# A small filler write added to the GpSimd gather loop of both edge phases, with a one-element SBUF scratch cell

A Trainium2 kernel in raw Bass, reviewed for correctness before it was run.

## The reference

~~~python
import numpy as np
import jax
import jax.numpy as jnp
def _softmax(x, axis=-1):
    return jax.nn.softmax(x, axis=axis)
def _gelu(x):
    return jax.nn.gelu(x, approximate=True)
def _silu(x):
    return jax.nn.silu(x)
def _sigmoid(x):
    return jax.nn.sigmoid(x)
def _layernorm(x, axis=-1, eps=1e-05):
    m = jnp.mean(x, axis=axis, keepdims=True)
    v = jnp.var(x, axis=axis, keepdims=True)
    return (x - m) / jnp.sqrt(v + eps)
def _scatter_add(tgt, idx, src, axis=0):
    return tgt.at[idx].add(src)
def _segment_sum(src, seg, n):
    return jax.ops.segment_sum(src, seg, n)
kernel_name = 'mk_gnn_preln_d2_gnn_r8_a16708'
def setup_inputs(seed: int=0):
    np.random.seed(seed)
    _w = jnp.asarray
    def _rec_inputs():
        import jax
        import jax.numpy as jnp
        _gk = jax.random.key(seed)
        x = -0.0003713 + 1 * jax.random.normal(jax.random.fold_in(_gk, 1), (12500, 256), jnp.float32)
        src = jax.random.randint(jax.random.fold_in(_gk, 2), (200000,), 0, 12500, jnp.int32)
        dst = jax.random.randint(jax.random.fold_in(_gk, 3), (200000,), 0, 12500, jnp.int32)
        _o = jnp.argsort(dst, stable=True)
        src = src[_o]
        dst = dst[_o]
        edge_weight1 = 0.000937891 + 0.999965 * jax.random.normal(jax.random.fold_in(_gk, 12), (200000, 1), jnp.float32)
        return (x, src, dst, edge_weight1)
    x, src, dst, edge_weight1 = _rec_inputs()
    def _L0_gnn_setup():
        import jax, jax.numpy as jnp
        import numpy as np
        DIM = 256
        H = 8
        HD = DIM // H
        N = 6250
        E = 100000
        FFN = 4 * DIM
        EPS = 1e-05
        def layer_norm(x, g, b):
            mu = jnp.mean(x, axis=-1, keepdims=True)
            var = jnp.mean((x - mu) ** 2, axis=-1, keepdims=True)
            return (x - mu) * jax.lax.rsqrt(var + EPS) * g + b
        def _mhsa(h, edge_bias, src, dst, Wq, Wk, Wv, Wp, bp):
            n = h.shape[0]
            Q = (h @ Wq).reshape(n, H, HD)
            K = (h @ Wk).reshape(n, H, HD)
            V = (h @ Wv).reshape(n, H, HD)
            score = jnp.einsum('ehd,ehd->eh', K[src], Q[dst]) / np.sqrt(HD) + edge_bias
            m = jax.ops.segment_max(score, dst, num_segments=n)
            ex = jnp.exp(score - m[dst])
            denom = jax.ops.segment_sum(ex, dst, num_segments=n)
            attn = ex / denom[dst]
            out = jax.ops.segment_sum(attn[:, :, None] * V[src], dst, num_segments=n)
            return out.reshape(n, DIM) @ Wp + bp
        key = jax.random.key(seed)
        ks = jax.random.split(key, 16)
        s = 1.0 / np.sqrt(DIM)
        inp = {'h': jax.random.normal(ks[0], (N, DIM), jnp.float32), 'edge_bias': jax.random.normal(ks[1], (E, 1), jnp.float32), 'src': jax.random.randint(ks[2], (E,), 0, N, jnp.int32), 'dst': jax.random.randint(ks[3], (E,), 0, N, jnp.int32), 'Wq': jax.random.normal(ks[4], (DIM, DIM), jnp.float32) * s, 'Wk': jax.random.normal(ks[5], (DIM, DIM), jnp.float32) * s, 'Wv': jax.random.normal(ks[6], (DIM, DIM), jnp.float32) * s, 'Wp': jax.random.normal(ks[7], (DIM, DIM), jnp.float32) * s, 'bp': jnp.zeros((DIM,), jnp.float32), 'ln1_g': jnp.ones((DIM,), jnp.float32), 'ln1_b': jnp.zeros((DIM,), jnp.float32), 'ln2_g': jnp.ones((DIM,), jnp.float32), 'ln2_b': jnp.zeros((DIM,), jnp.float32), 'W1': jax.random.normal(ks[8], (DIM, FFN), jnp.float32) * s, 'b1': jnp.zeros((FFN,), jnp.float32), 'W2': jax.random.normal(ks[9], (FFN, DIM), jnp.float32) * (1.0 / np.sqrt(FFN)), 'b2': jnp.zeros((DIM,), jnp.float32)}
        return inp
    _L0_gnn_all = _L0_gnn_setup()
    _L0_gnn_in = {k: v for k, v in _L0_gnn_all.items() if k in ('Wq', 'Wk', 'Wv', 'Wp', 'bp', 'ln1_g', 'ln1_b', 'ln2_g', 'ln2_b', 'W1', 'b1', 'W2', 'b2')}
    del _L0_gnn_all
    def _L1_gnn_setup():
        import jax, jax.numpy as jnp
        import numpy as np
        N_NODES = 6250
        N_EDGES = 100000
        IN_DIM = 256
        OUT_DIM = 32
        NUM_HEADS = 8
        key = jax.random.key(seed)
        ks = jax.random.split(key, 9)
        h = jax.random.normal(ks[0], (N_NODES, IN_DIM), dtype=jnp.float32)
        src = jax.random.randint(ks[1], (N_EDGES,), 0, N_NODES, dtype=jnp.int32)
        dst = jax.random.randint(ks[2], (N_EDGES,), 0, N_NODES, dtype=jnp.int32)
        s = 1.0 / np.sqrt(IN_DIM)
        W_lin = jax.random.uniform(ks[3], (IN_DIM, IN_DIM), jnp.float32, -s, s)
        b_lin = jax.random.uniform(ks[4], (IN_DIM,), jnp.float32, -s, s)
        W_gat = jax.random.normal(ks[5], (IN_DIM, NUM_HEADS * OUT_DIM), dtype=jnp.float32) * s
        attn_l = jax.random.normal(ks[6], (NUM_HEADS, OUT_DIM), dtype=jnp.float32) * 0.1
        attn_r = jax.random.normal(ks[7], (NUM_HEADS, OUT_DIM), dtype=jnp.float32) * 0.1
        gat_bias = jnp.zeros((NUM_HEADS * OUT_DIM,), dtype=jnp.float32)
        return {'h': h, 'src': src, 'dst': dst, 'W_lin': W_lin, 'b_lin': b_lin, 'W_gat': W_gat, 'attn_l': attn_l, 'attn_r': attn_r, 'gat_bias': gat_bias}
    _L1_gnn_all = _L1_gnn_setup()
    _L1_gnn_in = {k: v for k, v in _L1_gnn_all.items() if k in ('W_lin', 'b_lin', 'W_gat', 'attn_l', 'attn_r', 'gat_bias')}
    del _L1_gnn_all
    return {'x': x, 'src': src, 'dst': dst, 'edge_weight1': edge_weight1, 'L0_gnn_Wq': _L0_gnn_in['Wq'], 'L0_gnn_Wk': _L0_gnn_in['Wk'], 'L0_gnn_Wv': _L0_gnn_in['Wv'], 'L0_gnn_Wp': _L0_gnn_in['Wp'], 'L0_gnn_bp': _L0_gnn_in['bp'], 'L0_gnn_ln1_g': _L0_gnn_in['ln1_g'], 'L0_gnn_ln1_b': _L0_gnn_in['ln1_b'], 'L0_gnn_ln2_g': _L0_gnn_in['ln2_g'], 'L0_gnn_ln2_b': _L0_gnn_in['ln2_b'], 'L0_gnn_W1': _L0_gnn_in['W1'], 'L0_gnn_b1': _L0_gnn_in['b1'], 'L0_gnn_W2': _L0_gnn_in['W2'], 'L0_gnn_b2': _L0_gnn_in['b2'], 'L1_gnn_W_lin': _L1_gnn_in['W_lin'], 'L1_gnn_b_lin': _L1_gnn_in['b_lin'], 'L1_gnn_W_gat': _L1_gnn_in['W_gat'], 'L1_gnn_attn_l': _L1_gnn_in['attn_l'], 'L1_gnn_attn_r': _L1_gnn_in['attn_r'], 'L1_gnn_gat_bias': _L1_gnn_in['gat_bias']}
def reference(x, src, dst, edge_weight1, L0_gnn_Wq, L0_gnn_Wk, L0_gnn_Wv, L0_gnn_Wp, L0_gnn_bp, L0_gnn_ln1_g, L0_gnn_ln1_b, L0_gnn_ln2_g, L0_gnn_ln2_b, L0_gnn_W1, L0_gnn_b1, L0_gnn_W2, L0_gnn_b2, L1_gnn_W_lin, L1_gnn_b_lin, L1_gnn_W_gat, L1_gnn_attn_l, L1_gnn_attn_r, L1_gnn_gat_bias):
    import jax
    import jax.numpy as jnp
    def _L0_gnn_ref(h, edge_bias, src, dst, Wq, Wk, Wv, Wp, bp, ln1_g, ln1_b, ln2_g, ln2_b, W1, b1, W2, b2):
        import jax, jax.numpy as jnp
        import numpy as np
        DIM = 256
        H = 8
        HD = DIM // H
        N = 6250
        E = 100000
        FFN = 4 * DIM
        EPS = 1e-05
        def layer_norm(x, g, b):
            mu = jnp.mean(x, axis=-1, keepdims=True)
            var = jnp.mean((x - mu) ** 2, axis=-1, keepdims=True)
            return (x - mu) * jax.lax.rsqrt(var + EPS) * g + b
        def _mhsa(h, edge_bias, src, dst, Wq, Wk, Wv, Wp, bp):
            n = h.shape[0]
            Q = (h @ Wq).reshape(n, H, HD)
            K = (h @ Wk).reshape(n, H, HD)
            V = (h @ Wv).reshape(n, H, HD)
            score = jnp.einsum('ehd,ehd->eh', K[src], Q[dst]) / np.sqrt(HD) + edge_bias
            m = jax.ops.segment_max(score, dst, num_segments=n)
            ex = jnp.exp(score - m[dst])
            denom = jax.ops.segment_sum(ex, dst, num_segments=n)
            attn = ex / denom[dst]
            out = jax.ops.segment_sum(attn[:, :, None] * V[src], dst, num_segments=n)
            return out.reshape(n, DIM) @ Wp + bp
        attn_out = _mhsa(h, edge_bias, src, dst, Wq, Wk, Wv, Wp, bp)
        h1 = layer_norm(h + attn_out, ln1_g, ln1_b)
        ffn_out = jax.nn.gelu(h1 @ W1 + b1, approximate=False) @ W2 + b2
        return layer_norm(h1 + ffn_out, ln2_g, ln2_b)
    def _L1_gnn_ref(h, src, dst, W_lin, b_lin, W_gat, attn_l, attn_r, gat_bias):
        import jax, jax.numpy as jnp
        import numpy as np
        N_NODES = 6250
        N_EDGES = 100000
        IN_DIM = 256
        OUT_DIM = 32
        NUM_HEADS = 8
        N = h.shape[0]
        h = h @ W_lin + b_lin
        h_in = h
        feat = (h @ W_gat).reshape(N, NUM_HEADS, OUT_DIM)
        el = jnp.sum(feat * attn_l, axis=-1)
        er = jnp.sum(feat * attn_r, axis=-1)
        e = jax.nn.leaky_relu(el[src] + er[dst], 0.2)
        m = jax.ops.segment_max(e, dst, num_segments=N)
        m = jnp.where(jnp.isfinite(m), m, 0.0)
        e = jnp.exp(e - m[dst])
        s = jax.ops.segment_sum(e, dst, num_segments=N)
        a = e / s[dst]
        msg = feat[src] * a[:, :, None]
        out = jax.ops.segment_sum(msg, dst, num_segments=N)
        out = out.reshape(N, NUM_HEADS * OUT_DIM) + gat_bias
        out = jax.nn.leaky_relu(out, 0.01)
        return h_in + out
    h = jnp.maximum(_layernorm(x, axis=-1), 0.0)
    x = x + _L0_gnn_ref(h, edge_weight1, src, dst, L0_gnn_Wq, L0_gnn_Wk, L0_gnn_Wv, L0_gnn_Wp, L0_gnn_bp, L0_gnn_ln1_g, L0_gnn_ln1_b, L0_gnn_ln2_g, L0_gnn_ln2_b, L0_gnn_W1, L0_gnn_b1, L0_gnn_W2, L0_gnn_b2)
    h = jnp.maximum(_layernorm(x, axis=-1), 0.0)
    x = x + _L1_gnn_ref(h, src, dst, L1_gnn_W_lin, L1_gnn_b_lin, L1_gnn_W_gat, L1_gnn_attn_l, L1_gnn_attn_r, L1_gnn_gat_bias)
    return x
_drawn_inputs = setup_inputs
def setup_inputs(seed=0):
    import zlib
    import numpy as np
    out = dict(_drawn_inputs(seed))
    spreads = {'L0_gnn_bp': (0.0, 0.1),
     'L0_gnn_ln1_g': (1.0, 0.2),
     'L0_gnn_ln1_b': (0.0, 0.1),
     'L0_gnn_ln2_g': (1.0, 0.2),
     'L0_gnn_ln2_b': (0.0, 0.1),
     'L0_gnn_b1': (0.0, 0.1),
     'L0_gnn_b2': (0.0, 0.1),
     'L1_gnn_gat_bias': (0.0, 0.1)}
    factors = {'L1_gnn_attn_l': 7.546, 'L1_gnn_attn_r': 28.486}
    for name, (base, spread) in spreads.items():
        noise = np.random.default_rng([zlib.crc32(name.encode()), seed]).standard_normal(out[name].shape)
        drawn = base * np.exp(spread * noise) if base else spread * noise
        out[name] = jnp.asarray(drawn.astype(out[name].dtype))
    for name, factor in factors.items():
        out[name] = (out[name] * factor).astype(out[name].dtype)
    return out
~~~

## The kernel before

This version passed the check below.

Parts that the change does not touch are left out, as marked.

~~~python
from contextlib import ExitStack
import concourse.bass as bass
from concourse import mybir
F32 = mybir.dt.float32
I32 = mybir.dt.int32
ALU = mybir.AluOpType
ACT = mybir.ActivationFunctionType
AXX = mybir.AxisListType.X
P = 128
N, D, H, E = 12500, 256, 8, 200000
HD = D // H
FFN = 4 * D
FC = FFN // P
NT = -(-N // P)
NPAD = NT * P
SPAN = 2 * P
NSPAN = -(-E // SPAN)
ST = 8
CH = 2 * ST
RW = CH + 1
NB = -(-(NSPAN + NT) // ST)
NS = NB * ST
LC = -(-NSPAN // P)
HV = H * (HD + 1)
KVW = D + HV
FTW = HV + H
BIG = 1.0e30
EPS = 1e-5
NOWHERE = 1 << 20
RING = (2, 4)
FR = 6
assert NB % 2 == 0 and NB >= 6 and NS > NSPAN + NT - 1
class Chain:
    def __init__(self, eng, sem, per):
        self.eng, self.sem, self.per, self.k, self.n = eng, sem, per, 0, 0
    def start(self, n):
        self.k, self.n = 0, n
    def did(self, ins):
        ins.then_inc(self.sem, 1)
        self.k += 1
    def sync(self):
        self.eng.wait_ge(self.sem, self.n * self.per + self.k)
    def seq(self, ins):
        self.did(ins)
        self.sync()
    def end(self):
        assert self.k == self.per, (self.k, self.per)
class Blk:
    def __init__(self, n, layer):
        self.n, self.layer, self.c = n, layer, n + layer * NB
        self.par, self.quad, self.half = n % 2, n % 4, n // 2
        self.slot, self.glap = n % RING[layer], n // RING[layer]
        self.live = 0 <= n < NB
    def on(self, k):
        return Blk(self.n + k, self.layer)
def step_at(B, s):
    return B.on(s // ST), s % ST
def tiles(eng, turn):
    def at(t, quad, lap):
        turn(t, [(quad - k) % 4 for k in range(3)], [lap - (quad < k) for k in range(3)])
    for t in range(8):
        at(t, t % 4, t // 4)
    with eng.Fori(2, NT // 4) as i:
        for quad in range(4):
            at(4 * i + quad, quad, i)
    for t in range(NT // 4 * 4, NT + 2):
        at(t, t % 4, t // 4)
def m_turns(eng, turn):
    for t in range(6):
        turn(t)
    with eng.Fori(6, NT) as t:
        turn(t)
    for t in range(NT, NT + 4):
        turn(t)
def on(k, t):
    return not isinstance(t, int) or k <= t < NT + k
def wait(eng, sem, count):
    if isinstance(count, int) and count <= 0:
        return
    eng.wait_ge(sem, count)
def build(nc, x, last, edges, Wq, Wk, Wv, Wp, bp, g1, b1n, g2, b2n, W1, b1, W2, b2,
          Wl, bl, Wg, al, ar, gb, out):
    ctx = ExitStack()
    with ctx:
        def sb(name, shape, dt=F32):
            return ctx.enter_context(nc.sbuf_tensor(name, shape, dt))
        def sem(name):
            return ctx.enter_context(nc.semaphore(name))
        def dram(name, shape):
            return nc.dram_tensor(name, shape, F32, kind="Internal").ap()
        kv_tab = dram("kv_tab", (NPAD, KVW))
        q_tab = dram("q_tab", (NPAD, D))
        h_tab = dram("h_tab", (NPAD, D))
        ft_tab = dram("ft_tab", (NPAD, FTW))
        xh_tab = dram("xh_tab", (NPAD, D))
        sums = dram("sums", (NS * P, HV))
        ident = sb("ident", [P, P])
        ones = sb("ones", [P, P])
        lane = sb("lane", [P, P])
        steps = sb("steps", [P, NS])
        spanid = sb("spanid", [P, LC])
        tile_of = sb("tile_of", [P, NS])
        same = sb("same", [P, NS])
        tile_row = sb("tile_row", [1, NS], I32)
        endstep = sb("endstep", [1, NT], I32)
        endf = sb("endf", [1, NT])
        endq = sb("endq", [1, NT], I32)
        last_i = sb("last_i", [P, LC], I32)
        last_t = sb("last_t", [P, LC], I32)
        last_f = sb("last_f", [P, LC])
        last_s = sb("last_s", [P, LC])
        mhalf = sb("mhalf", [P, 1])
        GW = max(RING[0] * CH * KVW, RING[1] * CH * FTW)
        Gf = sb("Gf", [P, GW])[:, :]
        rows = [[Gf[:, k * CH * w:(k + 1) * CH * w].rearrange("p (c w) -> p c w", c=CH) for k in range(n)]
                for n, w in ((RING[0], KVW), (RING[1], FTW))]
        srcs = sb("srcs", [P, NS, 2], I32)
        dlocs, lks, bms = [sb(n, [P, NS, 2]) for n in ("dlocs", "lks", "bms")]
        er_all = sb("er_all", [P, NT * H])
        span_row = sb("span_row", [P, LC])
        qs = sb("qs", [P, ST, D])
        oh = sb("oh", [P, 4, CH, P])
        oht = sb("oht", [P, 2, 4, P])
        oh0 = sb("oh0", [P, 2, 2])
        prod = sb("prod", [P, 2, 2, D])
        absd = sb("absd", [P, 2, 4, P])
        ev = sb("ev", [P, 4, 2, HV])
        acc = sb("acc", [P, 2, ST, HV])
        accr = sb("accr", [P, HV])
        arep = sb("arep", [P, P])
        ats = sb("ats", [P, P + 1])
        wa = sb("wa", [P, 1])
        sred = sb("sred", [P, P])
        slk = sb("slk", [P, P])
        S = sb("S", [P, P])
        scan1 = sb("scan1", [P, P])
        scan2 = sb("scan2", [P, P + 1])
        wlf = sb("wlf", [1, 3, H * RW + 1])
        U = sb("U", [1, H * RW + 1])
        Y = sb("Y", [1, H * RW + 1])
        ct = sb("ct", [1, H])
        xy = sb("xy", [1, 2, P])
        rx = sb("rx", [1, H])
        rexp = sb("rexp", [1, H])
        rm = sb("rm", [P, 2, H])
        df = sb("df", [P, P])
        ex = sb("ex", [P, 2, P])
        bank = [ctx.enter_context(nc.psum_tensor(f"bank{i}", [P, 512], F32)) for i in range(8)]
        used = [0]
        def carve(n):
            a = used[0]
            used[0] += n
            assert used[0] <= GW
            return Gf[:, a:a + n]
        st = sb("st", [P, 4, 6])
        mv = sb("mv", [P, 4, 2])
        vr = sb("vr", [P, 8])
        w_v = carve(2 * D).rearrange("p (k n) -> p k n", k=2)
        w_kq = carve(4 * D).rearrange("p (k n) -> p k n", k=2)
        xts, hts, hTs, kvos, qos, qns = [[carve(w) for _ in range(4)] for w in (D, D, D, KVW, D, D)]
        recf = carve(LC * 8 * P)
        rec = recf.rearrange("p (c f) -> p c f", c=LC)
        reci = recf.bitcast(I32).rearrange("p (c f) -> p c f", c=LC)
        used[0] = 0
        w_p = carve(2 * D).rearrange("p (k n) -> p k n", k=2)
        w_1 = carve(2 * FFN).rearrange("p (k n) -> p k n", k=2)
        w_2 = carve(FC * D).rearrange("p (k n) -> p k n", k=FC)
        w_l = carve(2 * D).rearrange("p (k n) -> p k n", k=2)
        w_ge = carve(2 * (D + 2 * H)).rearrange("p (k n) -> p k n", k=2)
        v_bp, v_g1, v_b1n, v_g2, v_b2n, v_b2, v_al, v_ar = [carve(D) for _ in range(8)]
        v_b1, v_bl = carve(FC), carve(2)
        xt, ht, xb, hb, h1b = [carve(D) for _ in range(5)]
        at_in, at, atT, den = carve(HV), carve(D), carve(D), carve(2 * H)
        y, y2, h1, h1T, gT = carve(D), carve(D), carve(D), carve(D), carve(FFN)
        z, z2, xm, h2, h2T, hlT, xh = [carve(D) for _ in range(7)]
        fo, wtmp = carve(FTW), carve(D)
        used[0] = 0
        v_gb = carve(D)
        fin_in, fin_xh = [[carve(w) for _ in range(FR)] for w in (HV, D)]
        fin_a, fin_b, fin_p, fin_n, fin_c, fin_o, fin_d = [[carve(w) for _ in range(3)] for w in (D, D, D, D, D, D, 2 * H)]
        dloc, lk, bm = [v[:, :, :].rearrange("p (b s) k -> p b (s k)", s=ST) for v in (dlocs, lks, bms)]
        ohf = oh[:, :, :, :].rearrange("p a c n -> p (a c n)")
        accf = acc[:, :, :, :].rearrange("p a s n -> p (a s n)")
        cmp_ = [(ohf if c < 4 else accf)[:, (c % 4) * NS:(c % 4 + 1) * NS] for c in range(LC)]
        dsts, prevs = [ohf[:, 4096 + k * 2 * NS:4096 + (k + 1) * 2 * NS].bitcast(I32).rearrange("p (u k) -> p u k", k=2)
                       for k in range(2)]
        mtv = ohf[:, 4096 + 2 * NS:4096 + 4 * NS].rearrange("p (u k) -> p u k", k=2)
        span_of = absd[:, :, :, :].rearrange("p a k n -> p (a k n)")[:, 0:NS]
        sel = qs[:, 0:LC, :]
        cmpe = [ev[:, :, :, :].rearrange("p a k n -> p (a k n)")[:, c * NT:(c + 1) * NT] for c in range(LC)]
        S_ = {}
        for name in """const_made gather_free stats_made setup_loaded path_dve path_pe w_loaded
            q_x0 q_x1 q_x2 q_x3 q_dve q_rstd q_relu q_tr q_hT q_mm q_ka q_st0 q_st1 q_st2 q_st3 q_vq
            rec_ld rec_f sel_made x_mm x_cp fields mask_made er_made
            m_w m_wge m_acc m_h m_x m_dve0 m_dve1 m_dve2 m_dve3 m_var1 m_var2 m_var3 m_rs1 m_rs2 m_rs3
            m_tr0 m_tr1 m_tr2 m_tr3 m_cp0 m_cp1 m_cp2 m_cp3 m_mm0 m_mm1 m_mm2 m_mm3 m_w1 m_gelu
            m_sxh m_sft m_rdacc m_fo m_xb m_hb m_h1b f_in0 f_in1 f_in2 f_in3 f_in4 f_in5 f_max f_rec f_att f_bias f_pos f_neg f_sub f_out f_st0 f_st1 f_st2""".split():
            S_[name] = sem(name)
        E_ = {}
        for name in """arep_made pat ats_made ohd oh_made oht_tr
            oht_cp oh0_made qexp prodd redd sadd smade s_tr scan_a rows_mm rows_cp row xy_cp cols_mm scan_b rx_made
            r_exp r_mm rm_made m_tr dmade ex_made ev_made agg accd resc init0 init1""".split():
            E_[name] = sem(name)
        qld = [sem(f"qld{s}") for s in range(ST)]
        acs = [[sem(f"acs{layer}{p}") for p in range(2)] for layer in range(2)]
        gat = [[[sem(f"gat{p}_{s}") for s in range(ST)] for p in range(2)],
               [[sem(f"gath{k}")] for k in range(RING[1])]]
        ROW = 4
        M0, M1, M2 = 2, 5, 8
        QN = 3
        block = ctx.enter_context(nc.Block())
        def hc(ap):
            return ap.rearrange("p (h c) -> p h c", h=H)
        def hv(ap):
            return ap.rearrange("p (h w) -> p h w", h=H)
        @block.sync
        def _(sp):
            sp.dma_start(last_i[:, :], last.rearrange("(p c) -> p c", c=LC)).then_inc(S_["setup_loaded"], 16)
            for w, src in ((w_v, Wv), (w_kq[:, :, 0:D], Wk), (w_kq[:, :, D:2 * D], Wq)):
                sp.dma_start(w, src.rearrange("(k p) n -> p k n", p=P)).then_inc(S_["w_loaded"], 16)
            for c in range(LC):
                sp.dma_start(reci[:, c, :], edges[c * P:(c + 1) * P, :]).then_inc(S_["rec_ld"], 16)
            def q_load(t, k):
                wait(sp, S_["q_dve"], QN * (t - 3))
                sp.dma_start(xts[k], x[bass.ds(t * P, P), :]).then_inc(S_[f"q_x{k}"], 16)
            def q_store(t, k):
                sp.wait_ge(S_["q_relu"], t + 1)
                sp.dma_start(h_tab[bass.ds(t * P, P), :], hts[k]).then_inc(S_[f"q_st{k}"], 16)
                sp.wait_ge(S_["q_vq"], t + 1)
                sp.wait_ge(S_["q_ka"], 2 * t + 2)
                sp.dma_start(kv_tab[bass.ds(t * P, P), :], kvos[k]).then_inc(S_[f"q_st{k}"], 16)
                sp.dma_start(q_tab[bass.ds(t * P, P), :], qos[k]).then_inc(S_[f"q_st{k}"], 16)
            def q_turn(t, k):
                if not isinstance(t, int) or t + 3 < NT:
                    q_load(t + 3, (k + 3) % 4)
                if not isinstance(t, int) or t >= 2:
                    q_store(t - 2, (k + 2) % 4)
            for t in range(3):
                q_load(t, t)
            for t in range(4):
                q_turn(t, t)
            with sp.Fori(1, (NT - 3) // 4) as i:
                for k in range(4):
                    q_turn(4 * i + k, k)
            for t in range((NT - 3) // 4 * 4, NT + 2):
                q_turn(t, t % 4)
            for k in range(4):
                sp.wait_ge(S_[f"q_st{k}"], 48 * len(range(k, NT, 4)))
            sp.wait_ge(S_["path_dve"], 1)
            def q_rows(B, s):
                t = sp.value_load(tile_row[0:1, bass.ds(B.n * ST + s, 1)], min_val=0, max_val=NT - 1)
                wait(sp, E_["qexp"], (B.c - 1) * ST + s + 1)
                sp.dma_start(qs[:, s, :], q_tab[bass.ds(t * P, P), :]).then_inc(qld[s], 16)
            def q_phase():
                for b in range(NB):
                    for s in range(ST):
                        q_rows(Blk(b, 0), s)
                for par in range(2):
                    sp.wait_ge(acs[0][par], 32 * (NB // 2))
            q_phase()
            for w, src in ((w_p, Wp), (w_1, W1), (w_2, W2), (w_l, Wl), (w_ge[:, :, 0:D], Wg)):
                sp.dma_start(w, src.rearrange("(k p) n -> p k n", p=P)).then_inc(S_["m_w"], 16)
            for v, src in ((v_bp, bp), (v_g1, g1), (v_b1n, b1n), (v_g2, g2), (v_b2n, b2n), (v_b2, b2),
                           (v_al, al), (v_ar, ar)):
                sp.dma_start(v, src.partition_broadcast(P)).then_inc(S_["m_w"], 16)
            for v, src in ((v_b1, b1), (v_bl, bl)):
                sp.dma_start(v, src.rearrange("(c p) -> p c", p=P),
                             allow_slow_non_contiguous=True).then_inc(S_["m_w"], 16)
            def m_turn(t):
                if not isinstance(t, int) or t < NT:
                    wait(sp, S_["m_rdacc"], t)
                    e = sp.value_load(endstep[0:1, bass.ds(t, 1)], min_val=0, max_val=NS * P - 4 * P + 3)
                    sp.dma_start(at_in, sums[bass.ds(e, P, step=4), :]).then_inc(S_["m_acc"], 16)
                    wait(sp, S_["m_hb"], t)
                    sp.dma_start(ht, h_tab[bass.ds(t * P, P), :]).then_inc(S_["m_h"], 16)
                if not isinstance(t, int) or 2 <= t <= NT + 1:
                    wait(sp, S_["m_xb"], t - 2)
                    sp.dma_start(xt, x[bass.ds((t - 2) * P, P), :]).then_inc(S_["m_x"], 16)
                if not isinstance(t, int) or t >= 4:
                    u = t - 4
                    sp.wait_ge(S_["m_dve3"], u + 1)
                    sp.dma_start(xh_tab[bass.ds(u * P, P), :], xh).then_inc(S_["m_sxh"], 16)
                    sp.wait_ge(S_["m_fo"], 3 * u + 3)
                    sp.dma_start(ft_tab[bass.ds(u * P, P), :], fo).then_inc(S_["m_sft"], 16)
            m_turns(sp, m_turn)
            sp.wait_ge(S_["m_sxh"], 16 * NT)
            sp.wait_ge(S_["m_sft"], 16 * NT)
            for par in range(2):
                sp.wait_ge(acs[1][par], 32 * (NB // 2))
            sp.dma_start(v_gb, gb.partition_broadcast(P)).then_inc(S_["m_w"], 16)
            def f_load(t):
                k = t % FR
                wait(sp, S_["f_sub"], t - FR + 1)
                e = sp.value_load(endstep[0:1, bass.ds(t, 1)], min_val=0, max_val=NS * P - 4 * P + 3)
                sp.dma_start(fin_in[k], sums[bass.ds(e, P, step=4), :]).then_inc(S_[f"f_in{k}"], 16)
                sp.dma_start(fin_xh[k], xh_tab[bass.ds(t * P, P), :]).then_inc(S_[f"f_in{k}"], 16)
            for t in range(NT):
                f_load(t)
            for k in range(3):
                sp.wait_ge(S_[f"f_st{k}"], 16 * len(range(k, NT, 3)))
        @block.gpsimd
        def _(pool):
            cm = S_["const_made"]
            pool.memset(ident[:, :], 0.0).then_inc(cm, 1)
            pool.memset(ones[:, :], 1.0).then_inc(cm, 1)
            pool.memset(mhalf[:, :], -0.5).then_inc(cm, 1)
            pool.wait_ge(cm, 3)
            pool.affine_select(out=ident[:, :], in_=ident[:, :], compare_op=ALU.not_equal, fill=1.0,
                               base=0, pattern=[[-1, P]], channel_multiplier=1).then_inc(cm, 1)
            pool.iota(lane[:, :], [[1, P]], base=0, channel_multiplier=0,
                      allow_small_or_imprecise_dtypes=True).then_inc(cm, 1)
            pool.iota(steps[:, :], [[1, NS]], base=0, channel_multiplier=0,
                      allow_small_or_imprecise_dtypes=True).then_inc(cm, 1)
            pool.iota(spanid[:, :], [[1, LC]], base=0, channel_multiplier=LC,
                      allow_small_or_imprecise_dtypes=True).then_inc(cm, 1)
            pool.iota(span_row[:, :], [[P, LC]], base=0, channel_multiplier=1,
                      allow_small_or_imprecise_dtypes=True).then_inc(cm, 1)
            def rstd(k, ready, n, done):
                pool.wait_ge(ready, n + 1)
                pool.tensor_tensor(vr[:, 2 * k + 1:2 * k + 2], vr[:, 2 * k:2 * k + 1], mhalf[:, :],
                                   ALU.pow).then_inc(done, 1)
            pool.wait_ge(cm, 8)
            with pool.Fori(0, NT) as t:
                rstd(0, S_["q_rstd"], 2 * t, S_["q_rstd"])
            def edge_phase(layer):
                tab = (kv_tab, ft_tab)[layer]
                ring = RING[layer]
                def turn(B):
                    if not B.live:
                        return
                    for c in range(CH):
                        if c % 2 == 0 and B.n >= ring:
                            pool.wait_ge(E_["ev_made"], (B.c - ring) * ST + c // 2 + 1)
                            pool.sem_inc(S_["gather_free"], 1)
                        elif c == 0:
                            pool.sem_inc(S_["gather_free"], 1)
                        pool.indirect_dma_start(
                            out=rows[layer][B.slot][:, c, :], out_offset=None, in_=tab,
                            in_offset=bass.IndirectOffsetOnAxis(ap=srcs[:, B.n * ST + c // 2, c % 2:c % 2 + 1], axis=0),
                        ).then_inc(gat[layer][B.slot][c // 2 if layer == 0 else 0], 16)
                for b in range(NB + 2):
                    turn(Blk(b, layer))
            pool.wait_ge(S_["x_cp"], 16)
            for k in range(4):
                pool.wait_ge(S_[f"q_st{k}"], 48 * len(range(k, NT, 4)))
            edge_phase(0)
            pool.wait_ge(S_["m_w"], 16 * 15)
            def m_turn(t):
                if on(2, t):
                    pool.wait_ge(S_["m_dve1"], M1 * (t - 2) + M1)
                    wait(pool, S_["m_dve2"], M2 * (t - 3) + 1)
                    pool.tensor_tensor(h1b, h1, v_b2, ALU.add).then_inc(S_["m_h1b"], 1)
                for k, stage in ((2, 3), (3, 3), (1, 1)):
                    if on(stage, t):
                        rstd(k, S_[f"m_var{k}"], t - stage, S_[f"m_rs{k}"])
                if on(2, t):
                    pool.wait_ge(S_["m_x"], 16 * (t - 1))
                    wait(pool, S_["m_dve2"], M2 * (t - 3) + 5)
                    pool.tensor_tensor(xb, xt, v_b2n, ALU.add).then_inc(S_["m_xb"], 1)
                if on(0, t):
                    pool.wait_ge(S_["m_h"], 16 * (t + 1))
                    wait(pool, S_["m_dve1"], M1 * (t - 1) + 1)
                    pool.tensor_tensor(hb, ht, v_bp, ALU.add).then_inc(S_["m_hb"], 1)
            m_turns(pool, m_turn)
            pool.wait_ge(S_["m_sxh"], 16 * NT)
            pool.wait_ge(S_["m_sft"], 16 * NT)
            edge_phase(1)
            pool.wait_ge(S_["m_w"], 16 * 16)
            for t in range(NT + 1):
                if t < NT:
                    pool.wait_ge(S_["f_att"], t + 1)
                    wait(pool, S_["f_neg"], t - 2)
                    pool.tensor_tensor(fin_b[t % 3], fin_a[t % 3], v_gb, ALU.add).then_inc(S_["f_bias"], 1)
                if t >= 1:
                    u = t - 1
                    pool.wait_ge(S_["f_neg"], u + 1)
                    wait(pool, S_["f_out"], u - 2)
                    pool.tensor_tensor(fin_c[u % 3], fin_xh[u % FR], fin_n[u % 3], ALU.subtract).then_inc(S_["f_sub"], 1)
        @block.scalar
        def _(act):
            def copy(o, i_, s):
                act.activation(o, i_, ACT.Copy).then_inc(s, 1)
            act.wait_ge(S_["const_made"], 8)
            def q_turn(t, slots, laps):
                a, b, c = slots
                if not isinstance(t, int) or t < NT:
                    act.wait_ge(S_["q_dve"], QN * (t + 1))
                    wait(act, S_[f"q_st{a}"], 48 * laps[0])
                    act.activation(hts[a], qns[a], ACT.Relu).then_inc(S_["q_relu"], 1)
                if not isinstance(t, int) or 1 <= t <= NT:
                    act.wait_ge(S_["q_tr"], t)
                    wait(act, S_["q_mm"], t - 4)
                    copy(hTs[b], bank[b % 2][:, 0:D], S_["q_hT"])
                if not isinstance(t, int) or t >= 2:
                    act.wait_ge(S_["q_mm"], t - 1)
                    wait(act, S_[f"q_st{c}"], 48 * laps[2])
                    copy(kvos[c][:, 0:D], bank[2 + c % 2][:, 0:D], S_["q_ka"])
                    act.activation(qos[c], bank[2 + c % 2][:, D:2 * D], ACT.Copy,
                                   scale=float(HD) ** -0.5).then_inc(S_["q_ka"], 1)
                if isinstance(t, int) and t < 8:
                    step_records(t)
            def step_records(e):
                o = (srcs, dsts, prevs, bms)[e // 2]
                act.wait_ge(S_["x_mm"], e + 1)
                copy(o[:, 0:512, e % 2], bank[6][:, :], S_["x_cp"])
                copy(o[:, 512:NS, e % 2], bank[7][:, 0:NS - 512], S_["x_cp"])
            for c in range(LC):
                act.wait_ge(S_["rec_ld"], 16 * LC)
                copy(rec[:, c, 0:6 * P], reci[:, c, 0:6 * P], S_["rec_f"])
            tiles(act, q_turn)
            def distances(B, g):
                for k in range(4):
                    act.activation(absd[:, g % 2, k, :], lane[:, :], ACT.Abs, scale=-1.0,
                                   bias=dloc[:, B.n, 4 * g + k:4 * g + k + 1]).then_inc(E_["ohd"], 1)
            def onehots(B, g):
                act.wait_ge(E_["ohd"], 16 * B.c + 4 * g + 4)
                act.activation(oh[:, B.quad, 4 * g:4 * g + 4, :].rearrange("p c n -> p (c n)"),
                               absd[:, g % 2, :, :].rearrange("p c n -> p (c n)"), ACT.Relu, scale=-1.0,
                               bias=ones[:, 0:1]).then_inc(E_["oh_made"], 1)
            def turned(B, g):
                act.wait_ge(E_["oht_tr"], B.c * 4 + g + 1)
                if g == 2:
                    act.wait_ge(E_["oh0_made"], 2 * B.c + 2)
                copy(oht[:, g % 2, :, :].rearrange("p c n -> p (c n)"), bank[g % 2][:, :], E_["oht_cp"])
            def first_node(B):
                act.wait_ge(E_["oht_cp"], B.c * 4 + 1)
                copy(oh0[:, B.par, 0:1], oht[:, 0, 0, 0:1], E_["oh0_made"])
                act.activation(oh0[:, B.par, 1:2], oht[:, 0, 0, 0:1], ACT.Identity, scale=-1.0,
                               bias=ones[:, 0:1]).then_inc(E_["oh0_made"], 1)
            def links(B):
                act.wait_ge(E_["pat"], B.c + 1)
                act.activation(ats[:, 0:P], bank[7][:, 0:P], ACT.Copy,
                               accum_out=wa[:, 0:1]).then_inc(E_["ats_made"], 1)
            def row_values(B):
                act.wait_ge(E_["rows_mm"], B.c + 1)
                copy(wlf[0:1, :, 1:].rearrange("p q (h c) -> p q h c", c=RW)[:, :, :, 0:CH],
                     bank[7][0:1, 0:3 * P].rearrange("p (q h c) -> p q h c", q=3, c=CH), E_["rows_cp"])
            def entering(B):
                act.wait_ge(E_["row"], ROW * B.c + 2)
                copy(xy[0:1, 0, :].rearrange("p (h c) -> p h c", c=CH),
                     U[0:1, 0:H * RW].rearrange("p (h c) -> p h c", c=RW)[:, :, 0:CH], E_["xy_cp"])
                copy(xy[0:1, 1, :].rearrange("p (h c) -> p h c", c=CH),
                     Y[0:1, 1:].rearrange("p (h c) -> p h c", c=RW)[:, :, 1:RW], E_["xy_cp"])
            def rescale(B):
                act.wait_ge(E_["row"], ROW * B.c + 3)
                act.activation(rx[:, :], ct[:, :], ACT.Relu).then_inc(E_["rx_made"], 1)
                act.wait_ge(E_["rx_made"], B.c + 1)
                act.activation(rexp[:, :], rx[:, :], ACT.Exp, scale=-1.0).then_inc(E_["r_exp"], 1)
            def weights(B):
                act.wait_ge(E_["dmade"], B.c + 1)
                act.activation(ex[:, B.par, :], df[:, :], ACT.Exp).then_inc(E_["ex_made"], 1)
            def sum_store(layer, B, h):
                act.wait_ge(E_["accd"], B.c * ST + 4 * h + 4)
                r = (2 * B.n + h) * 4 * P
                act.dma_start(sums[r:r + 4 * P, :].rearrange("(p j) w -> p j w", j=4),
                              acc[:, B.par, 4 * h:4 * h + 4, :]).then_inc(acs[layer][B.par], 16)
            def er_rows(B, s):
                v = act.value_load(tile_row[0:1, bass.ds(B.n * ST + s, 1)], min_val=0, max_val=NT - 1)
                act.wait_ge(E_["qexp"], (B.c - 1) * ST + s + 1)
                copy(qs[:, s, 0:H], er_all[:, bass.ds(v * H, H)], S_["er_made"])
            def edge_phase(layer):
                def turn(B):
                    A = B.on(-1)
                    for s in range(ST):
                        if s == 1 and A.live:
                            row_values(A)
                        if s == 2 and A.live:
                            rescale(A)
                        if s == 6 and B.live:
                            links(B)
                            if B.on(1).live:
                                first_node(B.on(1))
                        if s % 2 == 0:
                            C, r = step_at(B, s + 4)
                            if C.live:
                                turned(C, r // 2)
                            C, r = step_at(B, s + 6)
                            if C.live:
                                distances(C, r // 2)
                        else:
                            C, r = step_at(B, s + 5)
                            if C.live:
                                onehots(C, r // 2)
                        C, r = step_at(B, s - 14)
                        if C.live and r % 4 == 3:
                            sum_store(layer, C, r // 4)
                        if layer == 1:
                            C, r = step_at(B, s + 4)
                            if C.live:
                                er_rows(C, r)
                        if s == 1 and A.live:
                            entering(A)
                        if s == 3 and A.live:
                            weights(A)
                z = Blk(0, layer)
                if layer == 1:
                    for s in range(4):
                        er_rows(z, s)
                for g in range(3):
                    distances(z, g)
                    onehots(z, g)
                for g in range(2):
                    turned(z, g)
                first_node(z)
                for b in range(NB + 2):
                    turn(Blk(b, layer))
            act.wait_ge(S_["fields"], 5)
            edge_phase(0)
            act.wait_ge(S_["m_w"], 16 * 15)
            def m_turn(t):
                if on(2, t):
                    act.wait_ge(S_["m_tr1"], t - 1)
                    copy(h1T, bank[4][:, 0:D], S_["m_cp1"])
                if on(4, t):
                    u = t - 4
                    act.wait_ge(S_["m_mm3"], u + 1)
                    wait(act, S_["m_sft"], 16 * u)
                    copy(hv(fo[:, 0:HV])[:, :, 0:HD], hv(bank[7][:, 0:D]), S_["m_fo"])
                    copy(fo[:, HV:FTW], bank[7][:, D:D + H], S_["m_fo"])
                    copy(er_all[:, bass.ds(u * H, H)], bank[7][:, D + H:D + 2 * H], S_["m_fo"])
                if on(2, t):
                    u = t - 2
                    for f in range(FC):
                        if f % 4 == 0:
                            act.wait_ge(S_["m_w1"], 2 * u + f // 4 + 1)
                        act.activation(gT[:, f * P:(f + 1) * P], bank[2 + f // 4][:, (f % 4) * P:(f % 4 + 1) * P],
                                       ACT.Gelu, bias=v_b1[:, f:f + 1]).then_inc(S_["m_gelu"], 1)
                if on(0, t):
                    act.wait_ge(S_["m_tr0"], t + 1)
                    copy(atT, bank[4][:, 0:D], S_["m_cp0"])
                if on(3, t):
                    u = t - 3
                    act.wait_ge(S_["m_tr2"], u + 1)
                    act.activation(h2T, bank[5][:, 0:D], ACT.Relu).then_inc(S_["m_cp2"], 1)
                    act.wait_ge(S_["m_mm2"], u + 1)
                    for c in range(2):
                        act.activation(hlT[:, c * P:(c + 1) * P], bank[6][:, c * P:(c + 1) * P], ACT.Identity,
                                       bias=v_bl[:, c:c + 1]).then_inc(S_["m_cp3"], 1)
            m_turns(act, m_turn)
            edge_phase(1)
            for t in range(NT + 3):
# ... lines 542 to 552 left out
        def _(pe):
# ... lines 554 to 648 left out
            def edge_phase(layer):
                def turn(B):
                    A = B.on(-1)
# ... lines 652 to 736 left out
        def _(dve):
            V = nc.vector
# ... lines 739 to 917 left out
            def edge_phase(layer):
                def turn(B):
                    A = B.on(-1)
# ... lines 921 to 1052 left out
_W = ["L0_gnn_Wq", "L0_gnn_Wk", "L0_gnn_Wv", "L0_gnn_Wp", "L0_gnn_bp", "L0_gnn_ln1_g", "L0_gnn_ln1_b",
      "L0_gnn_ln2_g", "L0_gnn_ln2_b", "L0_gnn_W1", "L0_gnn_b1", "L0_gnn_W2", "L0_gnn_b2",
      "L1_gnn_W_lin", "L1_gnn_b_lin", "L1_gnn_W_gat", "L1_gnn_attn_l", "L1_gnn_attn_r", "L1_gnn_gat_bias"]
def kernel(**inputs):
# ... lines 1057 to 1073 left out
    args = [nc.dram_tensor(f"in_{n}", v.shape, mybir.dt.from_np(v.dtype), kind="ExternalInput").ap()
            for n, v in arrays.items()]
    o = nc.dram_tensor("out_0", (N, D), F32, kind="ExternalOutput").ap()
# ... lines 1077 to 1080 left out
~~~

## The change

The edge phases gather table rows with one indirect DMA per column, issued from the GpSimd queue, sixteen per block. The change puts a tiny engine instruction, a `memset` of a one-element `spacer` cell, after every second gather, so that the gathers of one span are set apart from those of the next. The cell carries no data, so values, semaphore counts and the gather order stay as they were.

~~~diff
--- before.py
+++ after.py
@@ -109,8 +109,9 @@
         last_t = sb("last_t", [P, LC], I32)
         last_f = sb("last_f", [P, LC])
         last_s = sb("last_s", [P, LC])
         mhalf = sb("mhalf", [P, 1])
+        spacer = sb("spacer", [1, 1])
         GW = max(RING[0] * CH * KVW, RING[1] * CH * FTW)
         Gf = sb("Gf", [P, GW])[:, :]
         rows = [[Gf[:, k * CH * w:(k + 1) * CH * w].rearrange("p (c w) -> p c w", c=CH) for k in range(n)]
                 for n, w in ((RING[0], KVW), (RING[1], FTW))]
@@ -337,8 +338,10 @@
                         pool.indirect_dma_start(
                             out=rows[layer][B.slot][:, c, :], out_offset=None, in_=tab,
                             in_offset=bass.IndirectOffsetOnAxis(ap=srcs[:, B.n * ST + c // 2, c % 2:c % 2 + 1], axis=0),
                         ).then_inc(gat[layer][B.slot][c // 2 if layer == 0 else 0], 16)
+                        if c % 2 == 1:
+                            pool.memset(spacer[:, :], 0.0)
                 for b in range(NB + 2):
                     turn(Blk(b, layer))
             pool.wait_ge(S_["x_cp"], 16)
             for k in range(4):
~~~

## The check

The check is the build for the chip, then a run in the instruction-level simulator with its race detector on. The run must end, and the outputs must be finite and agree with the reference within bounds. The ways it can end:

A. it passes
B. a data race: two accesses to the same memory (SBUF, PSUM or DRAM) that nothing orders, a PSUM bank conflict among them
C. a semaphore race: a wait that different increments can meet, or an increment or clear that is not ordered with a wait and can change what the wait sees
D. deadlock or hang: instructions wait on each other for ever, whether the build finds the cycle, the simulator stops, or the run times out
E. NaN or inf turns up in an output or on the way
F. wrong values: finite, but they differ from the reference by more than the check allows
G. a read of memory that was never written or still holds another tile's data, or an access out of bounds
H. the build refuses the kernel: no space, an operand or instruction that the hardware rules do not allow, or a check of the builder such as low-precision accumulation
I. the chip stops the program with an error

## The review, before the run

The change adds one SBUF tensor, `spacer = sb("spacer", [1, 1])`, and one GpSimd instruction, `pool.memset(spacer[:, :], 0.0)`, at odd `c` in `turn`.

**Trip counts.** NSPAN = 782 and NT = 98, so NB = 110 and NS = 880. Each live block runs `c` from 0 to 15 and issues 8 memsets. The two layers together issue 2 × 110 × 8 = 1760. `turn` returns at `if not B.live`, so the two extra trips add none.

**Space.** The SBUF tensors sum to about 206.8 KB per partition. Gf takes 69,632 B (GW = 17,408 words), `oh` 32,768, the three field arrays 21,120 and `acc` 16,896. The usable limit is about 212,992 B. One more word, even padded, fits. Later tensors may move by a few bytes, but the operands are 4-byte types and stay aligned.

**Legality.** A GpSimd memset of one fp32 on one SBUF partition is ordinary; the kernel already fills `mhalf` this way. No PSUM is touched.

**Semaphores.** The memset has no `then_inc`, so no count changes. `gat[layer][B.slot]` still gets 16 per gather, and the waits on `ev_made` at `(B.c - ring) * ST + c // 2 + 1` are unchanged. `gather_free` still rises by 1 in each early block and by 8 in later ones. The memset waits for nothing, so it cannot close a cycle.

**Gather buffers.** `rows[layer][B.slot]` is still guarded by the `ev_made` wait at each even `c` once `B.n >= ring`. The index operand `srcs` was finished under `pool.wait_ge(S_["x_cp"], 16)`. The memset overlaps neither. `spacer` is its own allocation, outside the `carve` aliases of Gf.

**Numerics and unwritten reads.** Nothing reads `spacer`, so no value can change and no NaN can enter.

**The spacer cell itself.** This is the one place where two accesses meet. All 1760 memsets write the same four bytes.
- In block 0 of layer 0, the memset at `c == 1` is followed by the gathers for `c` = 2 and 3, then by the memset at `c == 3` on the same address.
- For `B.n < ring` there is no `wait_ge` between them. The only non-DMA instruction there is the `sem_inc` at `c == 0`.
- In later blocks an `ev_made` wait stands between them, but it counts an older block's consumption. No increment hangs on the memset, so no wait can observe its completion: no GpSimd compute instruction between it and the next memset carries one either.
- A later gather's completion does not help either. Issuing a DMA does not show that an earlier engine instruction has finished.

Only queue order separates the writes. On silicon that should be harmless: partition 0 always belongs to the same Q7 core, and a core takes its instructions in order. The Trainium skill's GPSIMD Engine Reference says consecutive Pool instructions are no barrier between cores, but its stale case is a read across cores.

The race detector may be stricter than silicon. The kernel treats one engine's own order as insufficient elsewhere. `pool.wait_ge(cm, 3)` precedes `affine_select` on `ident`. `rescale` waits on its own `rx_made`. `turned` waits on `oh0_made` at `g == 2` before overwriting `oht`, which the same engine has just read. That last one is a same-engine overwrite hazard that was given an explicit wait. Every GpSimd write shown before this change carries a `then_inc`; this one has none.

If the detector accepts queue order for two writes by one engine, the version passes. If it wants a completed semaphore wait, it stops at the second memset of the first block. No line in the code closes this.

**Least trust:** `pool.memset(spacer[:, :], 0.0)`, repeated on one address with no increment and no wait.

Chances: A 0.42, B 0.52, C 0.01, D 0.02, E 0.005, F 0.005, G 0.005, H 0.01, I 0.005.

Forecast: B.

## The result

The version failed with a data race.

~~~text
RaceCondition: Single-core race (core 0)
WRITE(spacer) without proper synchronization with prior op WRITE(spacer) which is Pool instruction #114, but this WRITE is only synchronized with Pool instructions through #111.
Prior Instruction I-17068 :  PL Memset out=[dt.float32@spacer_set:[[1, 1], [1, 1]]] mode=Const constant=0 
Current Instruction I-17075 :  PL Memset out=[dt.float32@spacer_set:[[1, 1], [1, 1]]] mode=Const constant=0 
~~~

## The repair

A later version passed the same check. Against the failing version:

~~~diff
--- before.py
+++ after.py
@@ -184,19 +184,19 @@
         accf = acc[:, :, :, :].rearrange("p a s n -> p (a s n)")
         cmp_ = [(ohf if c < 4 else accf)[:, (c % 4) * NS:(c % 4 + 1) * NS] for c in range(LC)]
         dsts, prevs = [ohf[:, 4096 + k * 2 * NS:4096 + (k + 1) * 2 * NS].bitcast(I32).rearrange("p (u k) -> p u k", k=2)
                        for k in range(2)]
         mtv = ohf[:, 4096 + 2 * NS:4096 + 4 * NS].rearrange("p (u k) -> p u k", k=2)
         span_of = absd[:, :, :, :].rearrange("p a k n -> p (a k n)")[:, 0:NS]
         sel = qs[:, 0:LC, :]
         cmpe = [ev[:, :, :, :].rearrange("p a k n -> p (a k n)")[:, c * NT:(c + 1) * NT] for c in range(LC)]
         S_ = {}
-        for name in """const_made gather_free stats_made setup_loaded path_dve path_pe w_loaded
+        for name in """const_made spaced gather_free stats_made setup_loaded path_dve path_pe w_loaded
             q_x0 q_x1 q_x2 q_x3 q_dve q_rstd q_relu q_tr q_hT q_mm q_ka q_st0 q_st1 q_st2 q_st3 q_vq
             rec_ld rec_f sel_made x_mm x_cp fields mask_made er_made
             m_w m_wge m_acc m_h m_x m_dve0 m_dve1 m_dve2 m_dve3 m_var1 m_var2 m_var3 m_rs1 m_rs2 m_rs3
             m_tr0 m_tr1 m_tr2 m_tr3 m_cp0 m_cp1 m_cp2 m_cp3 m_mm0 m_mm1 m_mm2 m_mm3 m_w1 m_gelu
             m_sxh m_sft m_rdacc m_fo m_xb m_hb m_h1b f_in0 f_in1 f_in2 f_in3 f_in4 f_in5 f_max f_rec f_att f_bias f_pos f_neg f_sub f_out f_st0 f_st1 f_st2""".split():
             S_[name] = sem(name)
         E_ = {}
         for name in """arep_made pat ats_made ohd oh_made oht_tr
             oht_cp oh0_made qexp prodd redd sadd smade s_tr scan_a rows_mm rows_cp row xy_cp cols_mm scan_b rx_made
@@ -334,19 +334,20 @@
                             pool.wait_ge(E_["ev_made"], (B.c - ring) * ST + c // 2 + 1)
                             pool.sem_inc(S_["gather_free"], 1)
                         elif c == 0:
                             pool.sem_inc(S_["gather_free"], 1)
                         pool.indirect_dma_start(
                             out=rows[layer][B.slot][:, c, :], out_offset=None, in_=tab,
                             in_offset=bass.IndirectOffsetOnAxis(ap=srcs[:, B.n * ST + c // 2, c % 2:c % 2 + 1], axis=0),
                         ).then_inc(gat[layer][B.slot][c // 2 if layer == 0 else 0], 16)
                         if c % 2 == 1:
-                            pool.memset(spacer[:, :], 0.0)
+                            wait(pool, S_["spaced"], B.c * ST + c // 2)
+                            pool.memset(spacer[:, :], 0.0).then_inc(S_["spaced"], 1)
                 for b in range(NB + 2):
                     turn(Blk(b, layer))
             pool.wait_ge(S_["x_cp"], 16)
             for k in range(4):
                 pool.wait_ge(S_[f"q_st{k}"], 48 * len(range(k, NT, 4)))
             edge_phase(0)
             pool.wait_ge(S_["m_w"], 16 * 15)
             def m_turn(t):
                 if on(2, t):
~~~

## Which parts matter

Each of these was run through the same check:

- only the part of the repair at lines 193 to 193 (from `for name in """const_made gather_free stats_made setup_loaded path_dve`) of the failing version: failed with a data race, as before

## Why

**The fault.** The lines are:

`if c % 2 == 1:`
`pool.memset(spacer[:, :], 0.0)`

All these memsets write the same cell, `spacer = sb("spacer", [1, 1])`. Every live block issues 8 of them. With NB = 110 and two layers that makes 1760 writes to one four-byte location, all from the GpSimd queue.

None carries a `then_inc`, so no semaphore counts its completion, and between two neighbouring memsets of one layer no wait stands for the end of the earlier one. Between them lie two indirect DMAs, and in blocks with `B.n >= ring` also a wait on `ev_made`. That wait counts an older block's use of its gathered rows. The DMAs increment `gat`, which reports their data and says nothing of the memset.

The message has this shape. A write to `spacer` meets a prior write to `spacer`, Pool instruction #114, while the current one "is only synchronized with Pool instructions through #111". The detector asks for an observed completion of the earlier write, and program order on the same engine is not enough for it here. Both instructions are printed as Memset, so this is a write after a write with no reader involved.

In code order the first such pair is the memsets at `c == 1` and `c == 3` of block 0 in layer 0. The message does not name a trip, and its numbers are not counted back to one here.

**The repair.** Two lines in the gather loop do the work:

`wait(pool, S_["spaced"], B.c * ST + c // 2)`
`pool.memset(spacer[:, :], 0.0).then_inc(S_["spaced"], 1)`

The increment makes each memset's completion visible, and the wait holds the next memset until every earlier one has completed. The count is exact:
- Before the memset of block index `B.c` at column `c`, `B.c * 8` memsets lie in earlier blocks and `c // 2` in this one.
- Since `B.c` is `n + layer * NB`, layer 1 begins at 880, which is what layer 0 leaves behind.
- The first wait is for 0, and the helper `wait` skips it.
- Each wait asks only for memsets already issued earlier in the same queue, so it cannot block for ever.

This orders the two writes; it does not hide them from the detector. Since the value is always 0.0 and no printed line reads `spacer`, it changes no output value.

The edit to the list of names only creates the semaphore. Alone it failed with the same race, so it cures nothing by itself. It is still required, because `S_["spaced"]` would not exist without it. The two loop lines without the name were not run. By reading, the increment without the wait would leave the writes unordered, and the wait without the increment would stop at its first non-zero count; neither was run.

**Not settled.** No run shows whether distinct cells, or one memset per block, would also pass. What the spacing gains or costs in time is not shown either.

## On a chip

Probably only the checker objects: every memset writes the same 0.0 to the same cell on partition 0, and no printed line reads it. The Trainium skill's "GPSIMD Engine Reference" says a core starts the next instruction as soon as it finishes its own share of the last, and partition 0 belongs to one core. This rests on that page and the code; no chip run is shown.

## The review in hindsight

The forecast was right, and the deciding step was "No increment hangs on the memset, so no wait can observe its completion", which holds here because no GpSimd compute instruction between it and the next memset carries one either. It looked for any semaphore that could stand for the end of the earlier write. It rejected `ev_made` as an older block's count and the gathers as saying nothing of an earlier engine instruction, and found nothing left.

It also read the kernel's habits as evidence about the detector: `pool.wait_ge(cm, 3)` before `affine_select`, the wait on `rx_made` in `rescale`, and a `then_inc` on every earlier GpSimd write shown. That moved it past the argument that one queue's order is enough on silicon.

The margin was thin, 0.52 against 0.42. The open point was whether the detector accepts queue order between two writes of one engine, and the run shows that here it does not. The forecast stop at the second memset of the first block fits code order, but the message does not confirm that trip.

## What to carry to other kernels

When a GpSimd instruction is added only for its place in a queue, treat its output as a buffer like any other: find the increment on the earlier write, or on a GpSimd compute instruction between it and the next one, and the wait before the next one, or an explicit drain between them. In this check two GpSimd writes to the same bytes, with no wait covering the first one's completion, counted as a race, even though the value was identical and no printed line read it. A new semaphore name alone changes nothing. Put the increment on the writing instruction, and check that the awaited count equals the number of earlier writes across all blocks and layers.
